# A change to a kernel

A Trainium2 kernel in raw Bass. Each change is traced through the code before it is run; then its result is given, and at the end why.

## The inputs

From the reference program:

~~~python
kernel_name = 'mk_gps_d1_gnn_r8_8e0326'
~~~

The reference program's inputs, by name, type and shape:

~~~text
x: float32 [384, 1024]
src: int32 [6528]
dst: int32 [6528]
edge_type_5: int32 [6528]
L0_gnn_edge_type_weights: float32 [4]
L0_gnn_wq: float32 [1024, 1024]
L0_gnn_bq: float32 [1024]
L0_gnn_wk: float32 [1024, 1024]
L0_gnn_bk: float32 [1024]
L0_gnn_wv: float32 [1024, 1024]
L0_gnn_bv: float32 [1024]
L0_gnn_wiq: float32 [1024, 1024]
L0_gnn_biq: float32 [1024]
L0_gnn_wik: float32 [1024, 1024]
L0_gnn_bik: float32 [1024]
L0_gnn_wiv: float32 [1024, 1024]
L0_gnn_biv: float32 [1024]
L0_gnn_wo: float32 [1024, 1024]
L0_gnn_bo: float32 [1024]
L0_mix_Wqkv: float32 [1024, 3072]
L0_mix_W1: float32 [64, 64]
L0_mix_b1: float32 [64]
L0_mix_W2: float32 [64, 1]
L0_mix_b2: float32 [1]
L0_mix_Wout: float32 [1024, 1024]
L0_mix_bout: float32 [1024]
L0_ffn_q_node_w: float32 [15, 1024]
L0_ffn_q_node_b: float32 [15]
L0_ffn_q_w1: float32 [16, 1024, 64]
L0_ffn_q_b1: float32 [16, 64]
L0_ffn_q_w2: float32 [16, 64, 1024]
L0_ffn_q_b2: float32 [16, 1024]
L0_ffn_k_node_w: float32 [15, 1024]
L0_ffn_k_node_b: float32 [15]
L0_ffn_k_w1: float32 [16, 1024, 64]
L0_ffn_k_b1: float32 [16, 64]
L0_ffn_k_w2: float32 [16, 64, 1024]
L0_ffn_k_b2: float32 [16, 1024]
L0_ffn_v_node_w: float32 [15, 1024]
L0_ffn_v_node_b: float32 [15]
L0_ffn_v_w1: float32 [16, 1024, 64]
L0_ffn_v_b1: float32 [16, 64]
L0_ffn_v_w2: float32 [16, 64, 1024]
L0_ffn_v_b2: float32 [16, 1024]
~~~

## The kernel

This version passes the check below. Parts that the changes do not touch are left out, as marked.

~~~python
from contextlib import ExitStack
import concourse.bass as bass
from concourse import mybir
F32 = mybir.dt.float32
F32R = mybir.dt.float32r
BF16 = mybir.dt.bfloat16
I32 = mybir.dt.int32
ALU = mybir.AluOpType
ACT = mybir.ActivationFunctionType
AX_X = mybir.AxisListType.X
P = 128
N = 384
D = 1024
NT = N // P
KT = D // P
MB = 256
GROUPS = D // MB
# ... lines 18 to 20 left out
ET = E // P
LEAVES = 16
# ... lines 23 to 25 left out
FFN_SCALE = D ** -0.5
# ... lines 27 to 30 left out
U_OUT = U_GNN + 3 * GROUPS
# ... lines 32 to 70 left out
        self.eng, self.sem, self.n, self.it, self.per = eng, sem, 0, None, 0
# ... lines 72 to 74 left out
        assert self.n - self.base == self.per, (self.n - self.base, self.per)
        self.n, self.it = self.base + self.per * turns, None
    def done(self, ins):
        self.n += 1
        ins.then_inc(self.sem, 1)
        self.eng.wait_ge(self.sem, self.n if self.it is None else self.it * self.per + self.n)
def fill_of(n):
    late = n.base >= U_FFN
    return Index(2 * n.base + PRE + (LN_FILLS - 2 * GROUPS if late else 0), n.it, 2 * n.step)
OUT_FILL0 = fill_of(Index(U_SORT)).value()
# ... lines 85 to 90 stand in the diff
    return Index(T_MIX0 + 14 * g.base + k, g.it, 14 * g.step)
T_GNN0 = 14 * GROUPS
def t_gnn(g, h, t):
    return Index(T_GNN0 + 14 * g.base + 3 * h + t + h // 2)
def t_inv(g, pair):
    return Index(T_GNN0 + 14 * g.base + 7 * pair + 6)
T_FFN0 = T_GNN0 + 14 * GROUPS
def hi_turn(f):
    r = f - T_GNN0
    return f if r < 0 else f - 2 * (r // 14) - (r % 14 > 6)
# ... lines 101 to 106 left out
def pv_gnn(g, h):
    return Index(PV_GNN0 + 4 * g.base + h, g.it, 4 * g.step)
PV_NODE = PV_GNN0 + 4 * GROUPS
PV_SEL = PV_NODE + 2
def s_of(kind, g, h, t):
    return Index((0 if kind == "mix" else 12 * GROUPS) + 12 * g.base + 3 * h + t, g.it, 12 * g.step)
S_FFN0 = 24 * GROUPS
def o_turn(o):
    b = o.base
    return b - PV_GNN0 + 4 * GROUPS + 1 if b >= PV_GNN0 else 4 * (b // 6) + b % 6 - 1
# ... lines 117 to 123 stand in the diff
        def region(name, kib, *layouts):
            made = []
            for layout in layouts:
                with ExitStack() as s:
                    made.append([s.enter_context(nc.sbuf_tensor(n, sh, dt)) for n, sh, dt in layout])
            sb(name, [P, int(kib * 256)], F32)
            return made
        def sem(name):
            return ctx.enter_context(nc.semaphore(name))
        ident = sb("ident", [P, P], F32)
# ... lines 134 to 139 left out
        (w4_hi,), (_, act_hi), (_, w1_raw, w1_hi, w1_lo, row_e), (_, mask01), (_, mask0, diag), \
            (_, oTm_hi, oTg_hi, y_acc, node_raw, node_hi, node_lo, neg_leaf, nsel, h_tmp, dec, lev1, lev2, lev3, sel,
             counts, before, rowf, starts, groupf, ones_b, tri_b), \
            (_, h_hi), (_, raw2, xg2), (vf_hi, _, pTf_hi, _, qf_hi, kf_hi, hT_hi, hT_lo), (_, pf_ring) = region(
# ... lines 144 to 150 left out
                [("hi_to_x2", [P, to_x], F32), ("oTm_hi", act3, F32R), ("oTg_hi", act3, F32R), ("y_acc", [P, NT, D], F32),
                 ("node_raw", [P, KT, 48], F32), ("node_hi", [P, KT, 48], F32R), ("node_lo", [P, KT, 48], F32R),
                 ("neg_leaf", [P, D], BF16), ("nsel", [P, N], BF16), ("h_tmp", [P, N], F32),
                 ("dec", [P, NT, 3, LEAVES], F32), ("lev1", [P, NT * 3, 2], F32), ("lev2", [P, NT * 3, 4], F32),
                 ("lev3", [P, NT * 3, 8], F32), ("sel", [P, NT * 3, LEAVES], F32),
# ... lines 156 to 159 left out
                [("hi_to_k2", [P, to_k], F32), ("raw2", [P, KT * MB], F32), ("xg2", [P, D], F32)],
                [("vf_hi", [P, NT, D], F32R), ("rest_of_slots01", [P, slots01 + pad - NT * D], F32), ("pTf_hi", [P, NT, N], F32R),
# ... lines 162 to 164 left out
        (w4_lo,), (_, act_lo), (_, hid, w2bd, eidx, ew), (_, mask2, rinv), \
            (_, ecol_i, ecol, ekey, edup, etmp, tri, junk), (_, oTm_lo, oTg_lo, bo_b, bout_b), (_, h_lo), (_, raw3, xg3), \
            (vf_lo, _, pTf_lo, _, qf_lo, kf_lo, xg01, selT, sel_g) = region(
# ... lines 168 to 175 left out
                [("lo_to_x2", [P, to_x], F32), ("oTm_lo", act3, F32R), ("oTg_lo", act3, F32R), ("bo_b", [P, D], F32),
                 ("bout_b", [P, D], F32)],
                [("lo_to_k", [P, to_k], F32), ("h_lo", act3, F32R)],
                [("lo_to_k2", [P, to_k], F32), ("raw3", [P, KT * MB], F32), ("xg3", [P, D], F32)],
                [("vf_lo", [P, NT, D], F32R), ("rest_of_slots01_lo", [P, slots01 + pad - NT * D], F32), ("pTf_lo", [P, NT, N], F32R),
                 ("rest_of_x_lo", [P, (KT - NT) * N], F32), ("qf_lo", act3, F32R), ("kf_lo", act3, F32R),
                 ("xg01", [P, 2, D], F32), ("selT", [P, ROWS], F32R), ("sel_g", [P, PAIRS, LEAVES], F32)])
# ... lines 183 to 188 left out
        (q_st, q_lo, k_st, v_st), (x1, b2_st, b1_st, b_raw) = region(
# ... lines 190 to 192 left out
                [("x1", [P, NT, D], F32), ("b2_st", [P, D], F32R), ("b1_st", [P, D], F32R), ("b_raw", [LEAVES, D], F32)])
        b1_by_group = b1_st[:, :].rearrange("p (g m) -> p g m", m=MB)
        top, low16 = slice(0, LEAVES), slice(32, 32 + LEAVES)
        v_hi, v_lo = v_st[:, :, :, 0, :], v_st[:, :, :, 1, :]
        (nat,), (o_acc,), (y_ring,), (out_sb,) = region(
            "region_nat", 12, [("nat", [P, NT, D], F32)], [("o_acc", act3, F32)],
            [("y_ring", [P, NT, D], F32)],
            [("out_sb", [P, NT, D], F32)])
        (x_sb,), (p_ring, pT_hi, pT_lo), (xT_hi, xT_lo, h_nat), (y_ring2,) = region(
            "region_x", 18, [("x_sb", [P, NT, D], F32)],
            [("p_ring", [P, PR, N], F32), ("pT_hi", [P, NT, N], F32R), ("pT_lo", [P, NT, N], F32R)],
            [("xT_hi", [P, 2, KT, P], F32R), ("xT_lo", [P, 2, KT, P], F32R), ("h_nat", [P, 2, MB], F32)],
            [("y_ring2", [P, NT, D], F32)])
        y_at = [(y_ring, y_ring2)[i // PAIRS][:, i % NT, :] for i in range(2 * PAIRS)]
# ... lines 207 to 254 left out
        leaf_ready = sem("leaf_ready")
        selT_ready, bias_zeroed, nsel_ready = sem("selT_ready"), sem("bias_zeroed"), sem("nsel_ready")
        b_hi_ready, b_ready, b1_masked = sem("b_hi_ready"), sem("b_ready"), sem("b1_masked")
        route_set, counts_ready, counted, rows_ready = sem("route_set"), sem("counts_ready"), sem("counted"), sem("rows_ready")
        rows_filled, rows_out = sem("rows_filled"), sem("rows_out")
        xg_in, sel_in = [sem(f"xg_in{s}") for s in range(4)], sem("sel_in")
        xT_full, xT_hi_ready, xT_ready = sem("xT_full"), sem("xT_hi_ready"), sem("xT_ready")
        st_full, st_done = sem("st_full"), sem("st_done")
        h_full, h_ready = sem("h_full"), sem("h_ready")
        hT_full, hT_hi_ready, hT_ready = sem("hT_full"), sem("hT_hi_ready"), sem("hT_ready")
# ... lines 265 to 270 stand in the diff
        block = ctx.enter_context(nc.Block())
        def flat(a):
            return a.rearrange("p a b -> p (a b)")
        def next_bias(col, s, it):
            return Index(col + 2, it, 4) if s == 0 else Index(col + 4, it, C_ZERO - (col + 4))
        @block.sync
        def _(sp):
            for t in range(NT):
                sp.dma_start(x_sb[:, t, :], x[t * P:(t + 1) * P, :]).then_inc(x_in[t], 16)
            for s in range(2):
                sp.dma_start(raw[:, s, :], wstream[s]).then_inc(raw_in[s], 16)
            for n in range(2, UNITS):
                if FILL_AT <= n < FILL_AT + 2 * NT:
                    f, part = divmod(n - FILL_AT, NT)
                    sp.dma_start(xs[f][part * MB:(part + 1) * MB, :], x[0:MB, :]).then_inc(rows_filled, 16)
                elif FILL_AT + 2 * NT <= n < FILL_AT + 2 * NT + 4:
                    f, half = divmod(n - FILL_AT - 2 * NT, 2)
                    sp.dma_start(xsel[f][half * N:(half + 1) * N, :], x[:, 0:LEAVES]).then_inc(rows_filled, 16)
                if U_DEEP + 2 <= n < U_DEEP + 4:
                    sp.wait_ge(g_full, OUT_FILL0)
                elif n >= U_DEEP + 4:
                    sp.wait_ge(w_lo_ready, lo_turn(n - 4) + 1)
                elif n - 2 in ON_POOL:
                    sp.wait_ge(w_lo_pool, lo_turn(n - 2) + 1)
# ... lines 295 to 302 stand in the diff
        @block.gpsimd
        def _(pool):
            own = Steps(pool, pool_step)
            def split_lo(n):
                pool.wait_ge(w_hi_ready, n + 1)
                nc.gpsimd.tensor_tensor(flat(w_lo[n % 2][:, :, :]), raw[:, n % 2, :], flat(w_hi[n % 2][:, :, :]),
                                        ALU.subtract).then_inc(w_lo_pool, 1)
            own.done(nc.gpsimd.memset(ident[:, :], 0.0))
            nc.gpsimd.affine_select(out=ident[:, :], in_=ident[:, :], compare_op=ALU.not_equal, fill=1.0, base=0,
                                    pattern=[[-1, P]], channel_multiplier=1).then_inc(consts_ready, 1)
            nc.gpsimd.memset(w1_raw[:, :], 0.0)
            own.done(nc.gpsimd.memset(w2bd[:, :, :], 0.0))
            for a in range(2):
                r = slice(a * DH, (a + 1) * DH)
                pool.dma_start(w1_raw[r, DH:2 * DH], w1m).then_inc(w1_in, 16)
                for m in range(2):
                    pool.dma_start(w2bd[r, m, 2 * m + a:2 * m + a + 1], w2m).then_inc(w1_in, 16)
# ... lines 320 to 335 left out
            pool.dma_start(table.rearrange("(t p m) a -> p t (m a)", t=NT, p=P), mask0[:, :, :]) \
# ... lines 337 to 354 left out
            for e in range(ET):
                nc.gpsimd.indirect_dma_start(table, bass.IndirectOffsetOnAxis(ap=eidx[:, e:e + 1], axis=0),
                                             ew[:, e:e + 1], None, bounds_check=N * N - 1, oob_is_err=False) \
# ... lines 358 to 360 left out
            for t in range(NT):
                pool.dma_start(mask8[t], table[t * P * N:(t + 1) * P * N, :].rearrange("(p m) a -> p (m a)", p=P)) \
                    .then_inc(table_in, 16)
            def split_mix(c):
                both = slice(2 * c, 2 * c + 2)
                own.done(nc.gpsimd.tensor_copy(oTm_hi[:, both, :], o_acc[:, both, :]))
                nc.gpsimd.tensor_tensor(oTm_lo[:, both, :], o_acc[:, both, :], oTm_hi[:, both, :],
                                        ALU.subtract).then_inc(split_done, 1)
            def split_gnn(gi):
                pool.wait_ge(t_free, t_inv(Index(gi), 1).value(1, 3))
                both = slice(2 * gi, 2 * gi + 2)
# ... lines 372 to 378 left out
                nc.gpsimd.tensor_tensor(oTg_lo[:, both, :], o_acc[:, both, :], oTg_hi[:, both, :], ALU.subtract) \
# ... lines 380 to 392 left out
            pool.dma_start(bo_b[:, :], bo.partition_broadcast(P)).then_inc(resid_in, 16)
            pool.dma_start(bout_b[:, :], bout.partition_broadcast(P)).then_inc(resid_in, 16)
# ... lines 395 to 400 left out
            pool.dma_start(node_raw[:, :, :], nodes).then_inc(node_in, 16)
            pool.wait_ge(o_free, pv_gnn(Index(GROUPS - 1), HG - 1).value(1, 2))
            pool.dma_start(b_raw[:, :], leaf_b[0]).then_inc(b_in, 16)
# ... lines 404 to 409 left out
            own.done(nc.gpsimd.affine_select(out=neg_leaf[:, :], in_=neg_leaf[:, :], compare_op=ALU.is_ge, fill=0.0,
                                             base=0, pattern=[[1, D]], channel_multiplier=-DH))
            nc.gpsimd.affine_select(out=neg_leaf[:, :], in_=neg_leaf[:, :], compare_op=ALU.is_ge, fill=0.0,
                                    base=DH - 1, pattern=[[-1, D]], channel_multiplier=DH).then_inc(leaf_ready, 1)
# ... lines 414 to 420 left out
            def bias_rows(k):
                pool.wait_ge(b_ready, k)
                pool.dma_start(b_raw[:, :], leaf_b[k]).then_inc(b_in, 16)
            def mask_b1(k):
                pool.wait_ge(b_in, 16 * (k + 1))
                own.done(nc.gpsimd.affine_select(out=b_raw[:, :], in_=b_raw[:, :], compare_op=ALU.is_ge, fill=-BIG,
                                                 base=0, pattern=[[1, D]], channel_multiplier=-DH))
                nc.gpsimd.affine_select(out=b_raw[:, :], in_=b_raw[:, :], compare_op=ALU.is_ge, fill=-BIG,
                                        base=DH - 1, pattern=[[-1, D]], channel_multiplier=DH).then_inc(b1_masked, 1)
            def rows_of(f, t):
                return bass.IndirectOffsetOnAxis(ap=row_of[:, NT * t + f:NT * t + f + 1], axis=0)
            def load_pair(i):
                f, p = divmod(i, PAIRS)
                if i >= 4:
                    pool.wait_ge(xT_full, 2 * (i - 3))
                elif i >= 2:
                    pool.wait_ge(g_full, OUT_FILL0)
                pool.dma_start(xg[i % 4], xs[f][p * P:(p + 1) * P, :]).then_inc(xg_in[i % 4], 16)
            def load_sel(f):
                if f:
                    pool.wait_ge(st_full, 2 * f)
                pool.dma_start(sel_g[:, :, :], xsel[f].rearrange("(s p) l -> p s l", p=P)).then_inc(sel_in, 16)
            def store_pair(i):
                f, p = divmod(i, PAIRS)
                pool.wait_ge(y_act, i + 1)
# ... lines 446 to 458 stand in the diff
            def sort_rows(f):
                for t in range(NT):
                    nc.gpsimd.indirect_dma_start(xs[f], rows_of(f + 1, t), nat[:, t, :], None,
                                                 bounds_check=ROWS - 1, oob_is_err=False).then_inc(rows_out, 16)
                    nc.gpsimd.indirect_dma_start(xsel[f], rows_of(f + 1, t), sel[:, NT * t + f + 1, :], None,
                                                 bounds_check=ROWS - 1, oob_is_err=False).then_inc(rows_out, 16)
                pool.wait_ge(rows_out, 16 * 2 * NT * (f + 1))
            sort_rows(0)
            load_sel(0)
# ... lines 468 to 477 left out
                    mask_b1(3)
                    load_sel(1)
            for i in range(PAIRS):
                if i < 2:
                    load_pair(PAIRS + 2 + i)
                store_pair(i)
                if i == 2:
                    bias_rows(4)
                    load_pair(PAIRS + 4)
# ... lines 487 to 495 stand in the diff
            act.dma_start(pp[:, :], pp_in).then_inc(small_in, 16)
            act.dma_start(ecol_i[:, :, :], ecols).then_inc(small_in, 16)
            def split_hi(n):
                s, to = raw_slot(n.base), w_slot(n.base)
                act.wait_ge(raw_in[s], 16 * raw_turn(n.base))
                if n.it is None and U_OUT + 6 <= n.base <= U_FFN:
                    act.wait_ge(wo_full, WO_END[n.base - U_OUT - 6])
                elif n.it is None and n.base >= U_SORT:
                    f, u = divmod(n.base - U_SORT - GROUPS, 2 * GROUPS)
                    if f < 0:
                        act.wait_ge(g_full, fill_of(n + -3).value())
                    elif u < GROUPS:
                        act.wait_ge(h_full, PAIRS * f + u + NT)
                    else:
                        act.wait_ge(y_full, 2 * (PAIRS * f + u - GROUPS + NT))
                elif not (n.it is None and n.base < 2):
                    act.wait_ge(g_full, fill_of(n + -1).value())
                nc.scalar.activation(flat(w_hi[to][:, :, :]), raws[s], ACT.Copy).then_inc(w_hi_ready, 1)
            def take_T(n, hi, tile, bias, func=ACT.Identity, tiles=(0, 1), banks=g_bank):
                for m in tiles:
# ... lines 516 to 519 left out
                    if bias is None:
                        ins = nc.scalar.activation(dst, src, ACT.Copy)
# ... lines 522 to 524 left out
            low, high = slice(0, DH), slice(DH, P)
            def take_K(n, m, col):
                act.wait_ge(g_full, (fill_of(n) + m).value(1, 1))
                for a, r in enumerate((low, high)):
                    if col is None:
                        ins = nc.scalar.activation(k_st[r, m, a, :], g_bank[m][r, 0:N], ACT.Copy)
# ... lines 531 to 534 left out
            def take_Q(n, m, col):
                act.wait_ge(g_full, (fill_of(n) + m).value(1, 1))
                for to_own in (True, False):
                    for a, r in enumerate((low, high)):
                        to = r if to_own else (high, low)[a]
                        if col is None:
                            ins = nc.scalar.activation(q_st[to, m, a, :], g_bank[m][r, 0:N], ACT.Copy)
# ... lines 542 to 545 left out
            def take_V(n, half):
                act.wait_ge(g_full, (fill_of(n) + half).value(1, 1))
                t0, nt = (0, 2) if half == 0 else (2, 1)
                nc.scalar.activation(v_hi[:, t0:t0 + nt],
                                     g_bank[half][:, 0:nt * MB].rearrange("p (t h d) -> p t h d", h=HG, d=DH),
                                     ACT.Copy).then_inc(g_hi, 1)
            def take_norm(fill0, t, halves=(0, 1)):
                for j in halves:
                    act.wait_ge(g_full, fill0 + 2 * t + j + 1)
                    nc.scalar.activation(act_hi[:, 4 * j:4 * j + 4, t * P:(t + 1) * P],
                                         ln_bank[fill0 > 0][t][j][:, :].rearrange("p (k n) -> p k n", n=P),
                                         ACT.Copy).then_inc(g_hi, 1)
# ... lines 558 to 581 left out
            def take_pT(tile_of, tiles=range(NT)):
                for t in tiles:
                    f = tile_of(t)
                    act.wait_ge(t_full, f.value(1, 1))
                    nc.scalar.activation(pT_hi[:, :, t * P:(t + 1) * P],
                                         t_bank[f.slot(2)][:, 0:N].rearrange("p (m n) -> p m n", n=P),
                                         ACT.Copy).then_inc(t_hi, 1)
            def take_o(g, h, o):
                act.wait_ge(o_full, o.value(1, 1))
                to, far = ((low, high), (high, low))[h % 2]
                nc.scalar.activation(o_acc[to, 2 * g.base + h // 2, :], o_bank[far, 0:N], ACT.Copy).then_inc(o_half, 1)
# ... lines 593 to 605 left out
            def take_alpha(g):
                act.wait_ge(t_full, t_mix(g, 1).value(1, 1))
                nc.scalar.activation(alpha, t_bank[1][:, 0:NT * HG], ACT.Copy).then_inc(t_hi, 1)
# ... lines 609 to 623 left out
            nc.scalar.activation(w1_hi[:, :], w1_raw[:, :], ACT.Copy).then_inc(w1_ready, 1)
# ... lines 625 to 659 left out
            for gi in range(GROUPS):
# ... lines 661 to 673 left out
                for h in range(HG):
                    def take(m):
                        if more and h == 2:
                            take_K(n + 3, m, None)
                        elif more:
                            take_chain(u + (0, 1, None, 2)[h], m)
                        elif h < 2:
                            take_chain(u + h, m)
                        elif h == 2:
                            take_K(n + 3, m, C_BIK)
                        elif m == 0:
# ... lines 685 to 754 left out
            nc.scalar.activation(flat(node_hi[:, :, :]), flat(node_raw[:, :, :]), ACT.Copy).then_inc(node_hi_ready, 1)
# ... lines 756 to 769 left out
            nc.scalar.activation(h_tmp[0:48, :], s_bank[0][0:48, 0:N], ACT.Copy).then_inc(o_free, 1)
# ... lines 771 to 774 left out
            def leaf_bias(k, to):
# ... lines 776 to 778 left out
                nc.scalar.activation(to[top, :], b_raw[:, :], ACT.Copy).then_inc(b_hi_ready, 1)
# ... lines 780 to 785 left out
            for r in (top, low16):
                nc.scalar.activation(selT[r, 0:N], o_bank[top, 0:N], ACT.Copy).then_inc(selT_ready, 1)
            def take_pair(i):
                if i >= 2:
                    act.wait_ge(h_full, i - 1)
                for j in range(2):
                    act.wait_ge(xT_full, 2 * i + j + 1)
                    nc.scalar.activation(xT_hi[:, i % 2, 4 * j:4 * j + 4, :],
                                         t_bank[j][:, :].rearrange("p (k n) -> p k n", n=P),
                                         ACT.Copy).then_inc(xT_hi_ready, 1)
            def take_sel(f, part):
                act.wait_ge(st_full, 2 * f + part + 1)
                for r in (top, low16):
                    last = nc.scalar.activation(selT[r, part * N:(part + 1) * N], o_bank[top, 0:N], ACT.Copy)
                last.then_inc(st_done, 1)
            def take_h(i):
                if i >= 2:
                    act.wait_ge(hT_full, i - 1)
                act.wait_ge(h_full, i + 1)
                nc.scalar.activation(h_nat[:, i % 2, :], g_bank[i % 2][:, 0:MB], ACT.Relu).then_inc(h_ready, 1)
            def take_hT(i):
                act.wait_ge(hT_full, i + 1)
# ... lines 808 to 814 stand in the diff
            def take_kT(c):
                t, j = divmod(c, 2)
                if c == 0:
                    act.wait_ge(w_lo_ready, lo_turn(U_SECOND[2] + 1) + 1)
                act.wait_ge(kT_full, c + 1)
                nc.scalar.activation(kf_hi[:, 4 * j:4 * j + 4, t * P:(t + 1) * P],
                                     t_bank[c % 2][:, :].rearrange("p (k n) -> p k n", n=P),
                                     ACT.Copy).then_inc(kT_hi_ready, 1)
            for u in range(GROUPS):
# ... lines 824 to 832 left out
            for f in range(2):
                i0, n0 = PAIRS * f, U_FIRST[f + 1]
                for p in range(PAIRS):
# ... lines 836 to 841 left out
                    elif p == 0:
                        split_hi(Index(n0 + 3))
                    elif p >= NT:
# ... lines 845 to 849 left out
                    if p == 2:
                        if f == 0:
                            act.wait_ge(g_full, OUT_FILL0)
                        else:
                            act.wait_ge(y_full, 2 * PAIRS)
                        leaf_bias(2 + 2 * f, b2_st)
                    take_h(i0 + p)
                for p in range(PAIRS):
# ... lines 858 to 864 left out
                    if f:
                        take_kT(p)
                    elif p in (2, 4):
                        take_pair(PAIRS + p // 4)
                    if (f, p) == (0, 2):
                        act.wait_ge(h_full, PAIRS)
                        leaf_bias(3, b1_st)
            def last_exp(t):
                q = S_FFN0 + t
# ... lines 874 to 893 stand in the diff
        @block.vector
        def _(dve):
            own = Steps(dve, dve_step)
            V = nc.vector
            for c, (s, k) in enumerate(((g_free, 2), (e_done, 3), (t_free, 2), (o_free, 1))):
                V.memset(small[:, 153 + c:154 + c], 0.0).then_inc(s, k)
            def split_lo(n):
                to = w_slot(n.base)
                dve.wait_ge(w_hi_ready, n.value(1, 1))
                V.tensor_tensor(flat(w_lo[to][:, :, :]), raws[raw_slot(n.base)], flat(w_hi[to][:, :, :]), ALU.subtract) \
                 .then_inc(w_lo_ready, 1)
            low, high = slice(0, DH), slice(DH, P)
# ... lines 906 to 908 left out
            def take_T(n, hi, lo, tile, bias, tiles=(0, 1)):
                for m in tiles:
# ... lines 911 to 915 left out
                    if bias is None:
                        ins = V.tensor_tensor(l2, src, h2, ALU.subtract)
                    else:
                        ins = V.scalar_tensor_tensor(l2, src, pp[:, bass.ds((bias + m).value(), 1)], h2,
                                                     ALU.add, ALU.subtract)
                    ins.then_inc(g_free, 1)
            def take_V(n, half):
                g_hi_wait(fill_of(n) + half)
                t0, nt = (0, 2) if half == 0 else (2, 1)
                V.tensor_tensor(v_lo[:, t0:t0 + nt],
                                g_bank[half][:, 0:nt * MB].rearrange("p (t h d) -> p t h d", h=HG, d=DH),
                                v_hi[:, t0:t0 + nt], ALU.subtract).then_inc(g_free, 1)
            def take_K(n, m, col):
                g_hi_wait(fill_of(n) + m)
                for a, (r, other) in enumerate(((low, high), (high, low))):
                    if col is None:
                        ins = V.tensor_tensor(k_st[other, m, a, :], g_bank[m][r, 0:N], k_st[r, m, a, :], ALU.subtract)
                    else:
                        ins = V.scalar_tensor_tensor(k_st[other, m, a, :], g_bank[m][r, 0:N],
                                                     pp[r, col + m:col + m + 1], k_st[r, m, a, :],
                                                     ALU.add, ALU.subtract)
                ins.then_inc(g_free, 1)
            def take_Q(n, m, col):
                g_hi_wait(fill_of(n) + m)
                for a, r in enumerate((low, high)):
                    if col is None:
                        ins = V.tensor_tensor(q_lo[r, m, a, :], g_bank[m][r, 0:N], q_st[r, m, a, :], ALU.subtract)
                    else:
                        ins = V.scalar_tensor_tensor(q_lo[r, m, a, :], g_bank[m][r, 0:N], pp[r, col + m:col + m + 1],
                                                     q_st[r, m, a, :], ALU.add, ALU.subtract)
# ... lines 946 to 951 left out
            def norm(src, n, t, chunks):
# ... lines 953 to 956 left out
                col = slice(t, t + 1)
# ... lines 958 to 965 left out
            def take_norm(fill0, t):
                for j in range(2):
                    g_hi_wait(Index(fill0 + 2 * t + j))
                    at = act_lo[:, 4 * j:4 * j + 4, t * P:(t + 1) * P]
                    V.tensor_tensor(at, ln_bank[fill0 > 0][t][j][:, :].rearrange("p (k n) -> p k n", n=P),
                                    act_hi[:, 4 * j:4 * j + 4, t * P:(t + 1) * P], ALU.subtract).then_inc(g_free, 1)
# ... lines 972 to 1008 left out
            def take_pT(tile_of, tiles=range(NT)):
                for t in tiles:
                    f = tile_of(t)
                    dve.wait_ge(t_hi, hi_turn(f.base) + 1)
                    cols = slice(t * P, (t + 1) * P)
                    V.tensor_tensor(pT_lo[:, :, cols], t_bank[f.slot(2)][:, 0:N].rearrange("p (m n) -> p m n", n=P),
                                    pT_hi[:, :, cols], ALU.subtract).then_inc(t_free, 1)
# ... lines 1016 to 1043 left out
            def add_out(n, half):
                cols = slice((n.base - U_OUT) * MB, (n.base - U_OUT + 1) * MB)
                dve.wait_ge(g_full, (fill_of(n) + half).value(1, 1))
                t0, nt = (0, 2) if half == 0 else (2, 1)
                at = y_acc[:, t0:t0 + nt, cols]
                V.tensor_tensor(at, at, g_bank[half][:, 0:nt * MB].rearrange("p (t m) -> p t m", m=MB),
# ... lines 1050 to 1071 left out
            V.tensor_tensor(w1_lo[:, :], w1_raw[:, :], w1_hi[:, :], ALU.subtract).then_inc(w1_ready, 1)
# ... lines 1073 to 1095 left out
            for gi in range(GROUPS):
# ... lines 1097 to 1112 left out
                for h in range(HG):
                    def take(m):
                        if more and h == 2:
                            take_K(n + 3, m, None)
                        elif more:
                            take_chain(u + (0, 1, None, 2)[h], m)
                        elif h < 2:
                            take_chain(u + h, m)
                        elif h == 2:
                            take_K(n + 3, m, C_BIK)
                        elif m == 0:
# ... lines 1124 to 1207 left out
            def add_wo(c, t):
                dve.wait_ge(wo_full, ((2, 3, 4), (5, 6, 8))[c][t])
                cols = slice(c * 512, (c + 1) * 512)
                own.done(V.tensor_tensor(x1[:, t, cols], y_acc[:, t, cols], wo_bank[c][t][:, :], ALU.add))
# ... lines 1212 to 1222 left out
            V.tensor_tensor(flat(node_lo[:, :, :]), flat(node_raw[:, :, :]), flat(node_hi[:, :, :]), ALU.subtract) \
# ... lines 1224 to 1255 left out
            for a in range(1, 4):
# ... lines 1257 to 1259 left out
                last = V.tensor_tensor(pair[:, :, :, 0], level[a - 1][:, :, :], pair[:, :, :, 1], ALU.subtract)
# ... lines 1261 to 1263 left out
            def first_linear(f, n, tile, banks=g_bank):
                if banks is g_bank:
                    split_lo(n + 1)
                for m in range(2):
# ... lines 1268 to 1274 left out
                    V.tensor_tensor(l2, h_tmp[:, :], h2, ALU.subtract).then_inc(g_free, 1)
            def leaf_bias(k, to):
                dve.wait_ge(b_hi_ready, k + 1)
                V.tensor_tensor(to[low16, :], b_raw[:, :], to[top, :], ALU.subtract).then_inc(b_ready, 1)
# ... lines 1279 to 1308 left out
            V.tensor_scalar(nsel[0:LEAVES, :], o_bank[0:LEAVES, 0:N], -1.0, 1.0, ALU.mult, ALU.add) \
# ... lines 1310 to 1315 left out
            def take_pair(i):
                for j in range(2):
                    dve.wait_ge(xT_hi_ready, 2 * i + j + 1)
                    at = slice(4 * j, 4 * j + 4)
                    V.tensor_tensor(xT_lo[:, i % 2, at, :], t_bank[j][:, :].rearrange("p (k n) -> p k n", n=P),
                                    xT_hi[:, i % 2, at, :], ALU.subtract).then_inc(xT_ready, 1)
            def take_hT(i):
                dve.wait_ge(hT_hi_ready, i + 1)
                p = i % PAIRS
# ... lines 1325 to 1331 stand in the diff
            def take_kT(c):
                t, j = divmod(c, 2)
                dve.wait_ge(kT_hi_ready, c + 1)
                at, cols = slice(4 * j, 4 * j + 4), slice(t * P, (t + 1) * P)
                V.tensor_tensor(kf_lo[:, at, cols], t_bank[c % 2][:, :].rearrange("p (k n) -> p k n", n=P),
                                kf_hi[:, at, cols], ALU.subtract).then_inc(kT_ready, 1)
            for u in range(GROUPS):
                n = Index(U_SECOND[0] + u)
                split_lo(n + 1)
# ... lines 1341 to 1347 left out
            for f in range(2):
                i0, n0 = PAIRS * f, U_FIRST[f + 1]
                for p in range(PAIRS):
# ... lines 1351 to 1354 left out
                    elif p == 0:
                        split_lo(Index(n0 + 3))
                    elif p >= NT:
# ... lines 1358 to 1362 left out
                for p in range(PAIRS):
# ... lines 1364 to 1369 left out
                    elif p in (2, 4):
                        take_pair(PAIRS + p // 4)
                    take_y(i0 + p)
                    if p == 0:
                        take_hT(i0 + PAIRS - 1)
                    if (f, p) == (0, 2):
                        leaf_bias(3, b1_st)
            def last_max(t):
                q = S_FFN0 + t
                dve.wait_ge(s_full, q + 1)
# ... lines 1380 to 1388 stand in the diff
                V.tensor_tensor(pTf_lo[:, :, at], t_bank[t % 2][:, 0:N].rearrange("p (m n) -> p m n", n=P),
# ... lines 1390 to 1407 stand in the diff
        def _(pe):
            mm = nc.tensor.matmul
            def product(out, pairs):
                todo = [(a[i], b[j]) for a, b in pairs for i, j in ((0, 0), (0, 1), (1, 0))]
                for c, (a, b) in enumerate(todo):
                    last = mm(out, a, b, start=c == 0, stop=c == len(todo) - 1)
                return last
            def unit_ready(n):
                if n.it is None and n.base in ON_POOL:
# ... lines 1417 to 1421 left out
            def gemm_T(n, src_hi, src_lo, k0=0, tiles=(0, 1), after=None, halfway=None, at_end=None,
                       between=None, hi_first=False, free=None):
                s = w_slot(n.base)
                for m in tiles:
# ... lines 1426 to 1428 left out
                    elif m == 0:
                        unit_ready(n)
                    pe.wait_ge(g_free, LN_FILLS - 4 + 2 if m == 0 and hi_first else free or f.value(1, 1))
                    out, c = g_bank[m][:, 0:N], slice(m * P, (m + 1) * P)
# ... lines 1433 to 1464 left out
            def gemm_N(n, src_hi, src_lo, k0, half, between=None):
                s = n.slot(2)
                if half == 0:
                    unit_ready(n)
                pe.wait_ge(g_free, (fill_of(n) + half).value(1, 1))
                for t in ((0, 1), (2,))[half]:
                    out = g_bank[half][:, (t % 2) * MB:(t % 2) * MB + MB]
                    c = slice(t * P, (t + 1) * P)
# ... lines 1473 to 1490 left out
            def head_scores(kind, g, h):
                m, a = h // 2, h % 2
                for t in range(NT):
# ... lines 1494 to 1498 left out
                    c = slice(t * P, (t + 1) * P)
# ... lines 1500 to 1514 left out
            def head_out(h, last_tile, o):
# ... lines 1516 to 1518 left out
                for c, (m, p) in enumerate(todo):
# ... lines 1520 to 1540 left out
            def hidden_layer(g, m):
                pe.wait_ge(o_free, pv_hid(g, m).value(1, 1))
                todo = [(w, a) for a in range(2) for w in (w1_hi, w1_lo)]
                for c, (w, a) in enumerate(todo):
# ... lines 1545 to 1655 left out
            for gi in range(GROUPS):
# ... lines 1657 to 1728 left out
                else:
                    pe.wait_ge(split_done, GROUPS)
                    for half in range(2):
                        gemm_N(n + 1, oTm_hi, oTm_lo, 0, half, between=in_W0)
                    for half in range(2):
                        gemm_N(n + 2, oTm_hi, oTm_lo, 0, half, between=in_W1)
# ... lines 1735 to 1742 left out
            for u in (2, 3):
                for half in range(2):
                    gemm_N(Index(U_OUT + u), oTm_hi, oTm_lo, 0, half, between=in_W2 if u == 2 else None)
# ... lines 1746 to 1761 left out
            def first_part(m, w, x, cols, start=False):
                for k in range(KT):
                    mm(t_bank[m][:, cols], w[0][:, k, m * P:(m + 1) * P], x[:, k, cols], start=start and k == 0,
                       stop=False)
            def wo_tile(c, kh, t, between=None):
# ... lines 1767 to 1772 left out
                ct = slice(t * P, (t + 1) * P)
# ... lines 1774 to 1802 left out
            early, late = slice(0, 2 * P), slice(2 * P, N)
            pe.wait_ge(node_ready, 1)
            pe.wait_ge(g_free, ln_fill + 2 + 2)
            node_scores(slice(0, P), False)
# ... lines 1807 to 1812 left out
            node_scores(slice(P, 2 * P), False)
# ... lines 1814 to 1817 left out
            node_scores(slice(2 * P, N), True)
            unit_ready(Index(U_FFN))
            for m in range(2):
                first_part(m, w0_hi, act_lo, slice(0, N))
                if m == 0:
                    node_tiles()
                first_part(m, w0_lo, act_hi, slice(0, N))
            def leaf_tiles():
                pe.wait_ge(sel_ready, 1)
                pe.wait_ge(o_free, PV_SEL + 1)
                for t in range(NT):
                    last = nc.tensor.transpose(o_bank[0:LEAVES, t * P:(t + 1) * P], sel[:, 3 * t, :], ident[:, :])
                last.then_inc(o_full, 1)
            def count():
                pe.wait_ge(counts_ready, 1)
                for t in range(NT):
                    out = s_bank[2][:, 12 * t:12 * t + 12]
                    todo = [(ones_b, 1, j) for j in range(NT)] + [(ones_b, 0, j) for j in range(t)] + [(tri_b, 0, t)]
                    for c, (a, which, j) in enumerate(todo):
# ... lines 1837 to 1842 left out
            for u in range(1, GROUPS):
                n = Index(U_FFN + u)
                def leaf_mask(m, out, u=u):
                    if u == 0 and m == 0:
                        pe.wait_ge(nsel_ready, 1)
                    cols = slice(u * MB + m * P, u * MB + (m + 1) * P)
                    return mm(out, neg_leaf[:, cols], nsel[:, :], start=False, stop=True)
                def in_first(m, k):
# ... lines 1851 to 1853 left out
                    if (u, m, k) == (1, 1, 1):
                        count()
# ... lines 1856 to 1878 left out
            _, group = nc.values_load_multi_w_load_instructions(
                group_of[0:1, 0:2 * PAIRS], engines=(mybir.EngineType.PE,), min_val=0, max_val=GROUPS - 1,
                skip_runtime_bounds_check_because="a count of three comparisons")
# ... lines 1882 to 1885 left out
            def sel_T(f, part):
# ... lines 1887 to 1891 left out
                for c in range(NT):
                    last = nc.tensor.transpose(o_bank[0:LEAVES, c * P:(c + 1) * P], sel_g[:, NT * part + c, :], ident[:, :])
# ... lines 1894 to 1903 left out
            def back_T(c):
                t, j = divmod(c, 2)
                pe.wait_ge(back_in[t], 16)
# ... lines 1907 to 1910 left out
                for q in range(4):
                    k = 4 * j + q
                    last = nc.tensor.transpose(t_bank[c % 2][:, q * P:(q + 1) * P], y_ring[:, t, k * P:(k + 1) * P],
                                               ident[:, :])
                last.then_inc(kT_full, 1)
            def first_pair(i, between):
                f, p = divmod(i, PAIRS)
# ... lines 1918 to 1937 left out
            def second_pair(i, between):
                f, p = divmod(i, PAIRS)
# ... lines 1940 to 1942 left out
                for half in range(2):
                    j = 2 * p + half
                    if j >= 3:
                        pe.wait_ge((y_act, y_dve)[(j - 3) % 2], PAIRS * f + (j - 3) // 2 + 1)
                    elif f:
                        pe.wait_ge(y_act, PAIRS)
                        pe.wait_ge(y_dve, PAIRS)
                    out = s_bank[j % 3][:, :]
                    for c in range(2):
                        hi, lo = (w_at(a, i, 4, 2 * c + half) for a in (w4_hi_half, w4_lo_half))
# ... lines 1953 to 1957 left out
                    mm(out, selT[:, p * P:(p + 1) * P], b2_st[:, half * 512:(half + 1) * 512],
                       start=False, stop=True).then_inc(y_full, 1)
                    between(half)
            for f in range(2):
# ... lines 1962 to 1971 left out
                for p in range(PAIRS):
                    def in_pair(half):
                        if (p, half) == (0, 1):
                            hidden_T(i0 + PAIRS - 1)
                        if f == 0 and half == 0 and p in (2, 4):
                            pair_T(PAIRS + p // 4)
                        if f and half == 0:
                            back_T(p)
                    second_pair(i0 + p, in_pair)
            def last_scores(t, between=None):
                q = S_FFN0 + t
                c = slice(t * P, (t + 1) * P)
                if t == 0:
                    pe.wait_ge(kT_ready, K_FILLS)
                pe.wait_ge((y_dve, y_act, y_dve)[t], 2 * PAIRS - (t == 0))
# ... lines 1987 to 1993 left out
            def last_T(t):
                pe.wait_ge(p_ready, 12 * GROUPS + t + 1)
                pe.wait_ge(t_free, T_FFN0 + t + 1)
                if t < 2:
                    pe.wait_ge(kT_ready, K_FILLS)
                for m in range(NT):
                    last = nc.tensor.transpose(t_bank[t % 2][:, m * P:(m + 1) * P],
                                               pf_ring[:, t, m * P:(m + 1) * P], ident[:, :])
                last.then_inc(t_full, 1)
            def in_scores(k):
                if k == 5:
                    last_T(0)
            last_scores(0)
# ... lines 2007 to 2023 stand in the diff
                                              for m in range(NT)]).then_inc(g_full, 1)
def kernel(**inputs):
    import numpy as np
    import concourse.bacc as bacc
    from concourse.bass_utils import run_bass_kernel_spmd
    def arr(name):
        return np.asarray(inputs[name])
    def units(w):
        return np.ascontiguousarray(w.reshape(KT, P, GROUPS, MB).transpose(2, 1, 0, 3)).reshape(GROUPS, P, KT * MB)
    def halves(w):
# ... lines 2034 to 2041 left out
    mq, mk, mv_ = (units(wqkv[:, i * D:(i + 1) * D]) for i in range(3))
    def leaf_rows(w):
        return np.ascontiguousarray(w.reshape(GROUPS, 2, P, D).transpose(0, 2, 1, 3)).reshape(GROUPS, P, KT * MB)
    first = {f: units(arr(f"L0_ffn_{f}_w1").transpose(1, 0, 2).reshape(D, D)) for f in "qkv"}
    second = {f: (units if f == "q" else leaf_rows)(arr(f"L0_ffn_{f}_w2").reshape(D, D)) for f in "qkv"}
# ... lines 2047 to 2051 left out
    for u, w in enumerate(list(t["wq"]) + list(t["wk"]) + list(t["wv"])):
# ... lines 2053 to 2058 left out
    wstream = np.stack(stream)
    assert wstream.shape == (UNITS, P, KT * MB)
    def wide(v):
        return np.broadcast_to(v.reshape(1, -1), (P, v.size))
    node_b = np.zeros((3, LEAVES), np.float32)
    nodes = np.zeros((3, LEAVES, D), np.float32)
    for i, f in enumerate("qkv"):
        node_b[i, :LEAVES - 1] = arr(f"L0_ffn_{f}_node_b")
        nodes[i, :LEAVES - 1] = arr(f"L0_ffn_{f}_node_w")
# ... lines 2068 to 2073 left out
    assert pp.shape == (P, PP)
    ecols = np.stack([arr(n).reshape(ET, P).T for n in ("src", "dst", "edge_type_5")], axis=1)
    def blocks(b):
        made = np.zeros((LEAVES, LEAVES, DH), np.float32)
        made[np.arange(LEAVES), np.arange(LEAVES)] = b
        return made.reshape(LEAVES, D)
    leaf_b = [arr("L0_ffn_q_b2")]
    for f in "kv":
        leaf_b += [blocks(arr(f"L0_ffn_{f}_b1")), arr(f"L0_ffn_{f}_b2")]
    arrays = {
        "x": arr("x"),
        "wstream": wstream,
        "ecols": ecols,
        "pp_in": pp,
        "w1m": arr("L0_mix_W1"),
        "w2m": arr("L0_mix_W2"),
        "bo": arr("L0_gnn_bo"),
        "bout": arr("L0_mix_bout"),
        "nodes": nodes.reshape(3 * LEAVES, KT, P).transpose(2, 1, 0),
        "leaf_b": np.stack(leaf_b),
    }
    nc = bacc.Bacc("TRN2", target_bir_lowering=False, num_devices=1)
    args = {}
    for name, a in arrays.items():
# ... lines 2098 to 2105 stand in the diff
    return r.results[0]["out_dram"]
~~~

## The check

Each version is built for the chip and then run in the instruction-level simulator with its race detector on. The run must end, and the outputs must be finite and agree with the reference within bounds. A version can fail by a data race, a semaphore race, a deadlock, NaN or inf, wrong values, a read of memory that it has not written, or a refusal by the build. The simulator fills memory that was never written with NaN and refuses most reads of bytes that still belong to an earlier tile.

## Change 1, to the kernel above

~~~diff
--- before.py
+++ after.py
@@ -85,6 +85,8 @@
 PAIRS = NT + GROUPS - 1
 ROWS = PAIRS * P
 K_FILLS = 2 * NT
+V_PAIRS = 1 * PAIRS
+LAST = ((0, 0), (1, 0), (0, 1), (1, 1), (2, 0), (2, 1))
 FILL_AT, FILLINGS = U_K0 + 8, 2 * NT + 4
 T_MIX0 = 0
 def t_mix(g, k):
@@ -117,7 +119,7 @@
 KEY_TILES = (ET + 3) // 4
 PR = 6
 TTR_START = 3.0e38
-def program(nc, x, wstream, ecols, pp_in, table, w1m, w2m, bo, bout, nodes, leaf_b, xs, xsel, ys, out):
+def program(nc, x, wstream, ecols, pp_in, table, w1m, w2m, bo, bout, nodes, leaf_b, xs, xsel, ys, yv, out):
     with ExitStack() as ctx:
         def sb(name, shape, dt):
             return ctx.enter_context(nc.sbuf_tensor(name, shape, dt))
@@ -265,6 +267,8 @@
         y_full, y_act, y_dve = sem("y_full"), sem("y_act"), sem("y_dve")
         y_out, back_in = [sem(f"y_out{i}") for i in range(NT)], [sem(f"back_in{t}") for t in range(NT)]
         kT_full, kT_hi_ready, kT_ready = sem("kT_full"), sem("kT_hi_ready"), sem("kT_ready")
+        v_out = [[sem(f"v_out{h}{i}") for i in range(NT)] for h in range(2)]
+        v_in = [[sem(f"v_in{h}{t}") for t in range(NT)] for h in range(2)]
         vf_hi_ready, vf_ready = sem("vf_hi_ready"), sem("vf_ready")
         out_ready, out_done = sem("out_ready"), sem("out_done")
         dve_step, act_step, pool_step = sem("dve_step"), sem("act_step"), sem("pool_step")
@@ -295,8 +299,8 @@
                 else:
                     sp.wait_ge(w_lo_ready, lo_turn(n - 2) + 1)
                 sp.dma_start(raws[raw_slot(n)], wstream[n]).then_inc(raw_in[raw_slot(n)], 16)
-            for i in range(2 * NT):
-                t, cols = i // 2, slice(i % 2 * 512, i % 2 * 512 + 512)
+            for i, (t, half) in enumerate(LAST):
+                cols = slice(half * 512, half * 512 + 512)
                 sp.wait_ge(out_ready, i + 1)
                 sp.dma_start(out[t * P:(t + 1) * P, cols], out_sb[:, t, cols]).then_inc(out_done, 16)
             sp.wait_ge(out_done, 16 * 2 * NT)
@@ -446,13 +450,25 @@
                 pool.wait_ge(y_dve, i + 1)
                 pool.dma_start(ys[f][p * P:(p + 1) * P, :], y_at[i]).then_inc(y_out[i % NT], 16)
             def bring_back(f):
-                if f:
-                    pool.wait_ge(kT_full, K_FILLS)
                 for s in y_out:
                     pool.wait_ge(s, 16 * (PAIRS // NT) * (f + 1))
                 for t in range(NT):
                     nc.gpsimd.indirect_dma_start(y_ring[:, t, :], None, ys[f], rows_of(f + 1, t),
                                                  bounds_check=ROWS - 1, oob_is_err=False).then_inc(back_in[t], 16)
+            def store_v(i, half):
+                p = i - V_PAIRS
+                pool.wait_ge((y_act, y_dve)[half], i + 1)
+                pool.dma_start(yv[half][p * P:(p + 1) * P, :], y_at[i][:, half * 512:(half + 1) * 512]) \
+                    .then_inc(v_out[half][p % NT], 16)
+            def bring_v(half):
+                if half == 0:
+                    pool.wait_ge(kT_full, K_FILLS)
+                for s in v_out[half]:
+                    pool.wait_ge(s, 16 * (PAIRS // NT))
+                for t in range(NT):
+                    nc.gpsimd.indirect_dma_start(y_ring[:, t, half * 512:(half + 1) * 512], None, yv[half],
+                                                 rows_of(2, t), bounds_check=ROWS - 1,
+                                                 oob_is_err=False).then_inc(v_in[half][t], 16)
             pool.wait_ge(rows_ready, 1)
             pool.wait_ge(ln_a, 2 * NT)
             pool.wait_ge(rows_filled, 16 * FILLINGS)
@@ -487,9 +503,11 @@
                 if i == 4:
                     load_pair(PAIRS + 5)
             bring_back(0)
-            for i in range(PAIRS, 2 * PAIRS):
-                store_pair(i)
-            bring_back(1)
+            for i in range(V_PAIRS, V_PAIRS + PAIRS):
+                for half in range(2):
+                    store_v(i, half)
+            for half in range(2):
+                bring_v(half)
         @block.scalar
         def _(act):
             own = Steps(act, act_step)
@@ -808,7 +826,9 @@
                 nc.scalar.activation(hT_hi[:, i % PAIRS, :, :], o_bank[:, 0:MB].rearrange("p (c n) -> p c n", n=P),
                                      ACT.Copy).then_inc(hT_hi_ready, 1)
             def take_y(i):
-                if i >= NT:
+                if i >= V_PAIRS + NT:
+                    act.wait_ge(v_out[0][i % NT], 16)
+                elif i >= NT:
                     act.wait_ge(y_out[i % NT], 16 * (i // NT))
                 act.wait_ge(y_full, 2 * i + 1)
                 nc.scalar.activation(y_at[i][:, 0:512], s_bank[2 * i % 3][:, :], ACT.Copy).then_inc(y_act, 1)
@@ -874,20 +894,24 @@
                 act.wait_ge(e_in, q + 1)
                 nc.scalar.activation(pf_ring[:, t, :], s_bank[q % 3][:, 0:N], ACT.Exp, bias=nbias[:, t:t + 1],
                                      scale=FFN_SCALE, accum_out=esum[:, t:t + 1]).then_inc(e_done, 1)
-            def take_v(t):
-                act.wait_ge(back_in[t], 32)
-                nc.scalar.activation(vf_hi[:, t, :], y_ring[:, t, :], ACT.Copy).then_inc(vf_hi_ready, 1)
+            def take_v(half, t):
+                cols = slice(half * 512, (half + 1) * 512)
+                act.wait_ge(v_in[half][t], 16)
+                nc.scalar.activation(vf_hi[:, t, cols], y_ring[:, t, cols], ACT.Copy).then_inc(vf_hi_ready, 1)
             def take_last(t):
                 act.wait_ge(t_full, T_FFN0 + t + 1)
                 nc.scalar.activation(pTf_hi[:, :, t * P:(t + 1) * P],
                                      t_bank[t % 2][:, 0:N].rearrange("p (m n) -> p m n", n=P),
                                      ACT.Copy).then_inc(t_hi, 1)
             last_exp(0)
+            act.wait_ge(y_full, 2 * (V_PAIRS + PAIRS))
+            for t in range(NT):
+                take_v(0, t)
             last_exp(1)
-            take_v(0)
+            take_v(1, 0)
+            take_v(1, 1)
             take_last(0)
-            take_v(1)
-            take_v(2)
+            take_v(1, 2)
             last_exp(2)
             take_last(1)
             take_last(2)
@@ -1325,7 +1349,9 @@
                 V.tensor_tensor(hT_lo[:, p, :, :], o_bank[:, 0:MB].rearrange("p (c n) -> p c n", n=P), hT_hi[:, p, :, :],
                                 ALU.subtract).then_inc(hT_ready, 1)
             def take_y(i):
-                if i >= NT:
+                if i >= V_PAIRS + NT:
+                    dve.wait_ge(v_out[1][i % NT], 16)
+                elif i >= NT:
                     dve.wait_ge(y_out[i % NT], 16 * (i // NT))
                 dve.wait_ge(y_full, 2 * i + 2)
                 V.tensor_copy(y_at[i][:, 512:1024], s_bank[(2 * i + 1) % 3][:, :]).then_inc(y_dve, 1)
@@ -1380,9 +1406,11 @@
                 own.done(V.reduce_max(nbias[:, t:t + 1], s_bank[q % 3][:, 0:N], AX_X))
                 V.tensor_scalar(nbias[:, t:t + 1], nbias[:, t:t + 1], -FFN_SCALE, None, ALU.mult) \
                  .then_inc(e_in, 1)
-            def take_v(t):
-                dve.wait_ge(vf_hi_ready, t + 1)
-                V.tensor_tensor(vf_lo[:, t, :], y_ring[:, t, :], vf_hi[:, t, :], ALU.subtract).then_inc(vf_ready, 1)
+            def take_v(half, t):
+                cols = slice(half * 512, (half + 1) * 512)
+                dve.wait_ge(vf_hi_ready, NT * half + t + 1)
+                V.tensor_tensor(vf_lo[:, t, cols], y_ring[:, t, cols], vf_hi[:, t, cols], ALU.subtract) \
+                 .then_inc(vf_ready, 1)
             def take_last(t):
                 dve.wait_ge(t_hi, hi_turn(T_FFN0 + t) + 1)
                 at = slice(t * P, (t + 1) * P)
@@ -1390,18 +1418,20 @@
                                 pTf_hi[:, :, at], ALU.subtract).then_inc(t_free, 1)
             last_max(0)
             normalise(pf_ring, Index(S_FFN0), 0)
+            for t in range(NT):
+                take_v(0, t)
             last_max(1)
             normalise(pf_ring, Index(S_FFN0 + 1), 1)
-            take_v(0)
+            take_v(1, 0)
+            take_v(1, 1)
             take_last(0)
-            take_v(1)
             last_max(2)
-            take_v(2)
+            take_v(1, 2)
             normalise(pf_ring, Index(S_FFN0 + 2), 2)
             take_last(1)
             take_last(2)
-            for i in range(2 * NT):
-                t, cols = i // 2, slice(i % 2 * 512, i % 2 * 512 + 512)
+            for i, (t, half) in enumerate(LAST):
+                cols = slice(half * 512, half * 512 + 512)
                 dve.wait_ge(g_full, OUT_FILL0 + i + 1)
                 V.tensor_tensor(out_sb[:, t, cols], g_bank[i % 2][:, :], x1[:, t, cols], ALU.add).then_inc(out_ready, 1)
         @block.tensor
@@ -2007,17 +2037,18 @@
             last_scores(1)
             last_scores(2, in_scores)
             last_T(1)
-            for i in range(2 * NT):
-                t, half = divmod(i, 2)
+            for i, (t, half) in enumerate(LAST):
                 c, cols = slice(t * P, (t + 1) * P), slice(half * 512, (half + 1) * 512)
                 if i == 0:
                     pe.wait_ge(h_ready, 2 * PAIRS)
                     pe.wait_ge(vf_ready, NT)
+                if i == 2:
+                    pe.wait_ge(vf_ready, 2 * NT)
                 if half == 0:
                     pe.wait_ge(t_free, T_FFN0 + t + 3)
                 if i >= 2:
                     pe.wait_ge(out_ready, i - 1)
-                if i == 1:
+                if i == 2:
                     last_T(2)
                 product(g_bank[i % 2][:, :], [((pTf_hi[:, m, c], pTf_lo[:, m, c]),
                                                (vf_hi[:, m, cols], vf_lo[:, m, cols]))
@@ -2098,8 +2129,9 @@
         arrays[name] = a = np.ascontiguousarray(a)
         args[name] = nc.dram_tensor(f"{name}_dram", a.shape, mybir.dt.from_np(a.dtype), kind="ExternalInput").ap()
     args["table"] = nc.dram_tensor("edge_table", (N * N, 1), F32).ap()
-    for name, shape in (("xs", (ROWS, D)), ("xsel", (ROWS, LEAVES)), ("ys", (ROWS, D))):
-        args[name] = [nc.dram_tensor(f"{name}{f}", shape, F32).ap() for f in range(2)]
+    for name, count, shape in (("xs", 2, (ROWS, D)), ("xsel", 2, (ROWS, LEAVES)), ("ys", 1, (ROWS, D)),
+                               ("yv", 2, (ROWS, 512))):
+        args[name] = [nc.dram_tensor(f"{name}{f}", shape, F32).ap() for f in range(count)]
     args["out"] = nc.dram_tensor("out_dram", (N, D), F32, kind="ExternalOutput").ap()
     program(nc, **args)
     r = run_bass_kernel_spmd(nc, [{f"{k}_dram": a for k, a in arrays.items()}], core_ids=[0])
~~~

### Trace

1. Hunks in order.
 - Constants: `V_PAIRS = 6` and `LAST`, six (t, half) pairs: (0,0), (1,0), (0,1), (1,1), (2,0), (2,1).
 - `program` gains the argument `yv`.
 - New semaphores `v_out[2][3]` and `v_in[2][3]`.
 - SP: output stores follow `LAST`, with waits on `out_ready`.
 - Pool: `bring_back` loses its `kT_full` wait; `store_v` and `bring_v` are new, on `yv`, `y_at`, `y_ring`.
 - Pool main: pairs 6..11 use `store_v`, then `bring_v(0)` and `bring_v(1)`.
 - Act `take_y`: pairs 9..11 wait on `v_out[0]`.
 - Act tail: `take_v(half, t)`, a `y_full` wait, a new order.
 - DVE `take_y`, `take_v`, the tail order and the output adds (`out_sb`, `g_bank`).
 - PE final loop: order `LAST`, a second `vf_ready` wait, and `last_T(2)` moved from `i == 1` to `i == 2`.
 - Host: `ys` becomes one tensor, `yv` two of shape (768, 512).

2. DRAM names and shapes. `ys[f]` is now indexed with f = 0 only: `store_pair(i)` runs for i in 0..5, and `bring_back` is called as `bring_back(0)`. `yv[half][p * P:(p + 1) * P, :]` has 512 columns, equal to the source `y_at[i][:, half * 512:(half + 1) * 512]`. The gather uses `rows_of(2, t)`, the same index form that `sort_rows` uses on 1024-wide and 16-wide tensors, so the indices count rows. The bound 767 fits. These shapes close.

3. Does `store_v` read finished bytes? For i = 6, half 0: wait `y_act` ≥ 7, and act increments it after writing columns 0:512 of `y_at[6]`. Half 1 waits `y_dve` ≥ 7, with DVE writing columns 512:1024. The last is i = 11: both reach 12. Every row block p = 0..5 of both `yv` tensors is written.

4. Is a slot of `y_ring2` overwritten too soon? Pair 9 uses slot 0 again. Act waits `v_out[0][0]` ≥ 16, which is the p = 0 store; the p = 3 store to the same semaphore is issued only after `y_act` ≥ 10, which follows that wait. So two DMAs never share the semaphore in flight, the hazard the Trainium skill's DMA page warns of. DVE does the same through `v_out[1]`. Pairs 6..8 wait `y_out[i % NT]` ≥ 32, and stores 0..5 deliver exactly 32 per slot.

5. Gather into `y_ring`. `bring_v(0)` waits `kT_full` ≥ 6, so every `back_T` transpose reading `y_ring` is complete; `bring_v(1)` follows on the same queue. Each gather waits `v_out[half]` ≥ 32 in all three slots, which means both stores of each have landed. The pool's order `store_v(11, 1)` then `bring_v(0)` needs `take_y` work and the `back_T` transposes, which precede the tails. No cycle here.

6. May act write `vf_hi` over the start of the hi region, which holds weight slots? It no longer inherits a wait on all pairs, because half 0 alone gates `v_in[0]`. The added `act.wait_ge(y_full, 2 * (V_PAIRS + PAIRS))` asks 24, and PE gives two per pair over 12 pairs, so it passes after the last second-layer product. DVE writes `vf_lo` after `vf_hi_ready`, transitively behind the same point. Closed by that wait.

7. `vf_hi_ready` counts. Act issues (0,0), (0,1), (0,2), (1,0), (1,1), (1,2), hence 1..6. DVE waits `NT * half + t + 1`: 1, 2, 3, 4, 5, 6. `vf_ready` at 3 covers half 0 for all t, at 6 both halves. PE asks 3 at i = 0 and 6 at i = 2, where half 1 first appears. `out_sb` shares the region with `y_ring`; the DVE output adds wait on `g_full`, which PE raises behind its `vf_ready` waits, so the `take_v` reads of the same columns are complete, and act's reads precede them through `vf_hi_ready`.

8. Tail trace as far as the final loop. PE runs `last_scores(0)`, `(1)`, then `(2, in_scores)` with `last_T(0)` at k == 5, then `last_T(1)`. Act's `last_exp(0)`, the half-0 copies, and `last_exp(1)` pair with DVE's `last_max(0)`, `normalise` 0, half-0 `take_v`, `last_max(1)`, `normalise` 1. `last_T(0)` and `last_T(1)` need `p_ready` for tiles 0 and 1, both supplied before DVE reaches `take_last(0)`. Act and DVE then pass `take_last(0)`, `take_v(1, 2)`, tile 2's exponent and `normalise` 2, and `take_last(1)`, since `last_T(1)` was issued before the loop.

9. PE final loop by hand.
 - i = 0, (0,0): `vf_ready` ≥ 3; `t_free` ≥ T_FFN0+3, satisfied by DVE `take_last(0)`. The product goes to `g_bank[0]`, `g_full` rises to OUT_FILL0+1.
 - i = 1, (1,0): `t_free` ≥ T_FFN0+4, satisfied by `take_last(1)`. The product goes to `g_bank[1]`. No `last_T(2)` here any longer.
 - i = 2, (0,1): `vf_ready` ≥ 6 passes. Half is 1, so no `t_free` wait. Then `if i >= 2: pe.wait_ge(out_ready, i - 1)`, which asks `out_ready` ≥ 1, and only after it `if i == 2: last_T(2)`.

10. Who raises `out_ready` to 1? The printed increment is the DVE output add, `.then_inc(out_ready, 1)`, in the loop after `take_last(1)` and `take_last(2)`. SP's first store waits `out_ready` ≥ 1 to read `out_sb`, so the count starts from these adds. DVE reaches the first add only after `take_last(2)`.

11. What does DVE `take_last(2)` need? It waits `t_hi` ≥ `hi_turn(T_FFN0 + 2) + 1`. With T_GNN0 = 56 and T_FFN0 = 112, r = 58 and hi_turn(114) = 114 - 8 - 0 = 106, so 107; tiles 0 and 1 give 105 and 106. The third value comes from act's `take_last(2)`. That one waits `t_full` ≥ T_FFN0 + 3 = 115, whose last increment comes from `last_T(2)` on PE.

12. Does that close a cycle? PE at i = 2 waits on `out_ready`, before `last_T(2)`. DVE's add waits in program order behind `take_last(2)`, which waits on act, which waits on `t_full` from `last_T(2)`. The engine queues are in order, and the waits sit in each engine's own stream, so nothing jumps ahead. With `last_T(2)` at i = 1, where the `out_ready` guard `i >= 2` is not met, the cycle did not exist. The g_bank[0] result of i = 0 sits complete with `g_full` raised, but DVE is parked short of it.

13. Remaining: SP's `LAST` loop and DVE's adds use the same (t, half) order, and DVE's adds and PE's products the same i % 2 banks, so they agree. SP would wait on `out_ready` ≥ 1 as well.

14. Weighing. The halves' stores, gathers and counts in steps 3 to 7 close with their waits, and no race was found ahead of the final loop. The cycle of steps 9 to 12 holds on every schedule: PE waits for the first output add, DVE for the third `pTf_hi` tile, act for the third transpose, which PE has not issued. The forecast is a deadlock in the final products, before any output store.

Verdict before the run: it deadlocks (chance of passing: 3 in 100).

### Result

The version deadlocked.

~~~text
DeadlockException: Deadlock detected!
simulate(): machine quiescent with 13 timeline(s) still parked — deadlock:
  Core 0: ACT waits for PE, PE waits for DVE, DVE waits for ACT.
  Core 0: ACT is stuck at I-1971 (Activation, kernel.py:903): t_full (Sem127) is 114 and must be >= 115. PE I-10186 (Matmult, kernel.py:2030) would add 1, but comes 3 instructions after I-10183, where PE is stuck.
  Core 0: PE is stuck at I-10183 (EventSemaphore, just before kernel.py:2030): out_ready (Sem205) is 0 and must be >= 1. DVE I-3651 (TensorTensor, kernel.py:1436) would add 1, but comes 1 instruction after I-3649, where DVE is stuck; 5 more instructions would add to it.
  Core 0: DVE is stuck at I-3649 (Tenso
~~~

## Trying a fix

Steps 9 to 12 found it: PE waits for `out_ready` 1 (it is 0) ahead of `last_T(2)`, while ACT needs `t_full` 115 (it is 114) and DVE is stuck before the first add. The cut message agrees. `last_T(2)` must be issued before that guard.

~~~diff
--- before.py
+++ after.py
@@ -2047,8 +2047,8 @@
                 if half == 0:
                     pe.wait_ge(t_free, T_FFN0 + t + 3)
+                if i == 2:
+                    last_T(2)
                 if i >= 2:
                     pe.wait_ge(out_ready, i - 1)
-                if i == 2:
-                    last_T(2)
                 product(g_bank[i % 2][:, :], [((pTf_hi[:, m, c], pTf_lo[:, m, c]),
                                                (vf_hi[:, m, cols], vf_lo[:, m, cols]))
~~~

At i = 2 `last_T(2)` needs only `p_ready` for tile 2, `t_free` at T_FFN0 + 3 and its inputs, all supplied before DVE's `take_last(2)`. Its transposes then free ACT, DVE and the first add. `t_bank[0]` is free after `take_last(0)`, and the counts stay as they were. The left risk is a race or wrong value in the final products, hidden so far; the traced waits on `vf_ready`, `t_free` and `out_ready` cover them. Chance of passing: 93 in 100.

The patched version passed the check.

The run confirms that the kernel ends race-free with right values; it was not run on a chip. The patch cures the ring and gives up nothing: `last_T(2)` still follows the first two of the three half-0 products, (0,0) and (1,0). "must be issued before that guard" is too strong: the guard could stay first if DVE issued its first add ahead of `take_last(2)`. That `p_ready` is supplied in time was a guess at the left-out lines of `normalise`.

## Why change 1 failed

The rule comes from the code: each engine's stream waits in order, so a wait may not stand ahead of an instruction that its own increment depends on. In the passing kernel `if i == 1: last_T(2)` ran on a trip where the `i >= 2` guard is not yet met. A chip would hang too (not run): the Trainium skill's hang guide lists an unsatisfiable set of semaphore waits as a usual cause.

The trace in hindsight. The forecast was right, and steps 9 to 12 decided it.

Step 6 is false in "It no longer inherits a wait on all pairs, because half 0 alone gates `v_in[0]`". The pool reaches `bring_v(0)` only after `store_v(11, 1)`, which waits `y_dve` ≥ 12, so `v_in[0]` already follows all 12 pairs, as step 5's own order implies. The `y_full` ≥ 24 wait is therefore not what alone closes the reuse.

Step 8 rests on left-out lines for who raises `p_ready`, and step 9 on the left-out earlier count of `t_free`. The message settles both, since PE is parked beyond those waits. The patched version's run bears out steps 3 to 7 on the halves' stores, gathers and counts.

To carry over. When a producer's instruction is moved later in its engine's stream, for instance to a later trip of a loop, check the waits that now stand before it, and follow each to its increment through the consumers' program order, to see whether that increment itself needs the moved instruction.
